# A change to a kernel

A Trainium2 kernel in raw Bass. Each change is traced through the code before it is run; then its result is given, and at the end why.

## The inputs

From the reference program:

~~~python
kernel_name = 'mk_xattn_ffn_d1_seqx_r8_776fa1'
_drawn_inputs = setup_inputs
def setup_inputs(seed: int=0):
    np.random.seed(seed)
    _w = jnp.asarray
    def _rec_inputs():
        import jax
        import jax.numpy as jnp
        _rk = jax.random.key(seed)
        x = 7.22e-05 + 1 * jax.random.normal(jax.random.fold_in(_rk, 1), (16, 128, 256), jnp.float32)
        _lenS = 128 - jax.random.randint(jax.random.fold_in(_rk, 7), (16,), 0, max(1, 128 // 4) + 1, jnp.int32)
        _lenS2 = 128 - jax.random.randint(jax.random.fold_in(_rk, 8), (16,), 0, max(1, 128 // 4) + 1, jnp.int32)
        _ctx_512P = jax.random.normal(jax.random.fold_in(_rk, 11), (16, 16, 64), jnp.float32)
        _ctx_512c = jax.random.dirichlet(jax.random.fold_in(_rk, 511), 0.3 * jnp.ones((16,), jnp.float32), (16, 128))
        _ctx_512t = jnp.einsum('bsk,bkd->bsd', _ctx_512c, _ctx_512P)
        _ctx_512t = _ctx_512t * jax.lax.rsqrt(jnp.mean(jnp.square(_ctx_512t)) + 1e-12) * 0.953939
        ctx_512 = -0.000514642 + 1.00011 * (_ctx_512t + 0.3 * jax.random.normal(jax.random.fold_in(_rk, 611), (16, 128, 64), jnp.float32))
        return (x, ctx_512)
    x, ctx_512 = _rec_inputs()
    def _L0_xattn_setup():
        import jax, jax.numpy as jnp
        import numpy as np
        import math
        NUM_Q_HEADS = 32
        NUM_KV_HEADS = 8
        key = jax.random.key(seed)
        k1, k2, k3 = jax.random.split(key, 3)
        B, S, E = (2, 256, 256)
        kv_E = NUM_KV_HEADS * (E // NUM_Q_HEADS)
        q = jax.random.normal(k1, (B, S, E), dtype=jnp.float32)
        k = jax.random.normal(k2, (B, S, kv_E), dtype=jnp.float32)
        v = jax.random.normal(k3, (B, S, kv_E), dtype=jnp.float32)
        return {'q': q, 'k': k, 'v': v}
    _L0_xattn_all = _L0_xattn_setup()
    _L0_xattn_in = {k: v for k, v in _L0_xattn_all.items() if k in ()}
    del _L0_xattn_all
    def _L0_ffn_setup():
        import jax, jax.numpy as jnp
        import numpy as np
        NUM_ACT = 2
        key = jax.random.key(seed)
        k1, k2, k3, k4, k5 = jax.random.split(key, 5)
        B, S, D, I, E = (4, 64, 256, 512, 8)
        x = jax.random.normal(k1, (B, S, D), dtype=jnp.float32)
        gate_w = jax.random.normal(k2, (E, D), dtype=jnp.float32) * 0.02
        w1 = jax.random.normal(k3, (E, I, D), dtype=jnp.float32) * 0.02
        w2 = jax.random.normal(k4, (E, D, I), dtype=jnp.float32) * 0.02
        w3 = jax.random.normal(k5, (E, I, D), dtype=jnp.float32) * 0.02
        return {'x': x, 'gate_w': gate_w, 'w1': w1, 'w2': w2, 'w3': w3}
    _L0_ffn_all = _L0_ffn_setup()
    _L0_ffn_in = {k: v for k, v in _L0_ffn_all.items() if k in ('gate_w', 'w1', 'w2', 'w3')}
    del _L0_ffn_all
    return {'x': x, 'ctx_512': ctx_512, 'L0_ffn_gate_w': _L0_ffn_in['gate_w'], 'L0_ffn_w1': _L0_ffn_in['w1'], 'L0_ffn_w2': _L0_ffn_in['w2'], 'L0_ffn_w3': _L0_ffn_in['w3']}
def setup_inputs(seed=0):
    import zlib
    import numpy as np
    out = dict(_drawn_inputs(seed))
    spreads = {}
    factors = {'L0_ffn_gate_w': 5.254, 'L0_ffn_w1': 4.615, 'L0_ffn_w2': 4.568, 'L0_ffn_w3': 4.567}
    for name, (base, spread) in spreads.items():
        noise = np.random.default_rng([zlib.crc32(name.encode()), seed]).standard_normal(out[name].shape)
        drawn = base * np.exp(spread * noise) if base else spread * noise
        out[name] = jnp.asarray(drawn.astype(out[name].dtype))
    for name, factor in factors.items():
        out[name] = (out[name] * factor).astype(out[name].dtype)
    return out
~~~

## The kernel

This version passes the check below. Parts that the changes do not touch are left out, as marked.

~~~python
from contextlib import ExitStack
import concourse.bass as bass
from concourse import mybir
from concourse.bass import IndirectOffsetOnAxis
ALU = mybir.AluOpType
ACT = mybir.ActivationFunctionType
AX = mybir.AxisListType
F32 = mybir.dt.float32
BF16 = mybir.dt.bfloat16
F32R = mybir.dt.float32r
I32 = mybir.dt.int32
U32 = mybir.dt.uint32
P = 128
B, D, KV, G, HD = 16, 256, 8, 4, 8
H = KV * G
T = B * P
E, F, TOPK = 8, 512, 2
KC, FC = D // P, F // P
# ... lines 19 to 24 left out
QUAD = 4
STRIP = P // QUAD
# ... lines 27 to 39 stand in the diff
def constants():
    import numpy as np
# ... lines 42 to 51 left out
def build(nc, x, kT, v, gateT, w1T, w3T, w2T, cf, ci, out):
# ... lines 53 to 55 left out
    with ExitStack() as ctx:
# ... lines 57 to 59 left out
        def sb1(name, shape, dt=F32):
            return attention.enter_context(nc.sbuf_tensor(name, shape, dt))
        def sem(name):
            return ctx.enter_context(nc.semaphore(name))
        def sems(name, n):
            return [sem(f"{name}{i}") for i in range(n)]
        w2 = sb("w2", [P, E * FC * D])
        gate = sb("gate", [P, KC, E])
        cst = sb("cst", [P, C_END])
        tok_id = sb("tok_id", [P, B + 1], I32)
        ident = cst[:, C_ID:C_ID + P]
        identb = sb("identb", [P, P], BF16)
        trib = sb("trib", [P, P], BF16)
        onesb = sb("onesb", [P, P], BF16)
# ... lines 74 to 94 left out
        kst = sb1("kst", [P, KR, KV * P], BF16)
# ... lines 96 to 108 left out
        x2 = sb1("x2", [P, 2, D])
        stat1 = sb1("stat1", [P, B, 6])
        mv1 = sb1("mv1", [P, B, 2])
        rs1 = sb1("rs1", [P, 5, B])
# ... lines 113 to 119 stand in the diff
        topi = sb1("topi", [P, 2, 8], U32)
        topf = sb1("topf", [P, 2, TOPK])
        hot = sb1("hot", [P, 2, TOPK, E])
        hotb = sb1("hotb", [P, 2, E], BF16)
        seen = sb1("seen", [P, 2, E], BF16)
        dlt = sb1("dlt", [P, 3, 2])
# ... lines 126 to 130 left out
        whi = sb("whi", [P, 2, E * KC * F], F32R)
# ... lines 132 to 139 left out
        bank = [ctx.enter_context(nc.psum_tensor(f"bank{i}", [P, 512], F32)) for i in range(8)]
# ... lines 141 to 143 left out
        ps_a, ps_b = bank[6], bank[7]
        ps_h1, ps_h3 = bank[0:2], bank[2:4]
        ps_g, ps_y, ps_x = bank[4], bank[5], bank[6]
        in_id, in_small, in_k = sem("in_id"), sem("in_small"), sem("in_k")
        in_w13, in_w2 = sems("in_w13", 2), sem("in_w2")
        in_x, in_res, in_v = sems("in_x", XR), sems("in_res", 2), sems("in_v", VR)
# ... lines 150 to 160 stand in the diff
        neg_step, negT_ready, negT_read = sem("neg_step"), sem("negT_ready"), sem("negT_read")
        e_ready, exp_done, pv_done = sem("e_ready"), sem("exp_done"), sem("pv_done")
        oT_read, y_ready, y_step = sem("oT_read"), sem("y_ready"), sem("y_step")
        x2_ready, row_copied, tok_put = sem("x2_ready"), sem("row_copied"), sem("tok_put")
        xT2_ready, xT2_read, lg_ready, route = sem("xT2_ready"), sem("xT2_read"), sem("lg_ready"), sem("route")
        w_exp, w_step = sem("w_exp"), sem("w_step")
# ... lines 167 to 173 stand in the diff
        ROUTE, POS, DST, TABLE = 9, 3, 1, 14
        R_LG, R_TOP, R_DLT, R_IDX, R_IDF, R_HOT = 1, 3, 4, 6, 7, 8
# ... lines 176 to 183 stand in the diff
        ROLLED = (NT - FIRST - 1) // RING
        def tile_loop(engine, tile):
# ... lines 186 to 203 left out
        def _(sp):
            def load_x(b):
                if b >= XR:
                    sp.wait_ge(norm1, b - XR + 1)
                sp.dma_start(xin[:, b % XR, :], x[b * P:(b + 1) * P, :]).then_inc(in_x[b % XR], 16)
# ... lines 209 to 232 left out
            def write_q(b):
                sp.wait_ge(q_last, b + 1)
                sp.dma_start(qparts_d[b].rearrange("c j p s -> p (c j) s"),
                             qp[:, b % 2].rearrange("p c j s -> p (c j) s"))\
                    .then_inc(qparts_out[b % 2], 16)
            def stack_q(b):
# ... lines 239 to 247 left out
            def lay_neg(b):
                sp.wait_ge(negT_read, b + 1)
                if b >= QR:
                    sp.wait_ge(e_ready, 8 * (b - QR + 1))
# ... lines 252 to 259 stand in the diff
                    sp.wait_ge(in_w13[n % 2], 16 * (n // 2))
                sp.dma_start(w13[:, w, c:c + E * KC * F // W_PIECES],
                             (w1T, w3T)[w][:, c:c + E * KC * F // W_PIECES]).then_inc(in_w13[n % 2], 16)
# ... lines 263 to 266 left out
            for b in range(4):
                load_x(b)
            store_k(0, 1, 0, 3)
            store_k(1, 3, 3, 2)
# ... lines 271 to 285 stand in the diff
                    load_w13(2 * i)
                    load_w13(2 * i + 1)
                elif 4 <= i < 12:
# ... lines 289 to 302 stand in the diff
            pad_experts(sp, 0)
            sp.wait_ge(table, TABLE)
            def load_tile(j, u, r4):
# ... lines 306 to 312 stand in the diff
                    sp.wait_ge(xT_ready, j - RING + 1)
# ... lines 314 to 317 left out
        def _(pool):
# ... lines 319 to 324 left out
            def add_res(b):
                pool.wait_ge(y_step, 2 * b + 2)
                pool.wait_ge(in_res[b % 2], 16 * (b // 2 + 1))
                if b >= 2:
                    pool.wait_ge(x2_out[b % 2], 16 * (b // 2))
# ... lines 330 to 358 stand in the diff
                def then(ins):
                    n[0] += 1
                    ins.then_inc(done, 1)
                    pool.wait_ge(done, n[0])
                for _ in range(2):
# ... lines 364 to 366 left out
                    then(pool.tensor_tensor(f, f, h, ALU.mult))
                    then(pool.tensor_scalar(f, f, 15 / 8, None, ALU.add))
                    then(pool.tensor_tensor(y, y, f, ALU.mult))
                then(pool.tensor_tensor(nm, mv[:, lo:hi, 0], y, ALU.mult))
# ... lines 371 to 380 stand in the diff
                    pool.wait_ge(qparts_out[b % 2], 16 * (b // 2))
# ... lines 382 to 414 stand in the diff
            def add_out(j, r4):
                pool.wait_ge(y2_read, j + 1)
                pool.wait_ge(meta_done, j + 1)
                pool.indirect_dma_start(
                    out, IndirectOffsetOnAxis(ap=meta[:, r4, 0:1].bitcast(I32), axis=0),
                    ys[:, r4, :], None, compute_op=ALU.add).then_inc(added[r4], 16)
                pool.wait_ge(added[r4], ring_count(j, r4) + 16)
            for j in range(NT):
                add_out(j, j % RING)
# ... lines 424 to 435 stand in the diff
            def score_group(b, g):
                if g == 0:
                    pe.wait_ge(qst_in[b % QR], 16 * len(RUNS) * (b // QR + 1))
                    pe.wait_ge(kst_in[b % KR], 16 * (b // KR + 1))
# ... lines 440 to 449 left out
            def neg_transpose(b, ranked):
# ... lines 451 to 470 left out
            def pv(b, r):
# ... lines 472 to 481 left out
            def y_transpose(b, routed):
# ... lines 483 to 485 left out
                if routed >= 0:
                    pe.wait_ge(route, ROUTE * routed + R_LG)
                for g in range(G):
# ... lines 489 to 558 stand in the diff
                if not known_below(j, 1):
                    pe.wait_ge(xhi_done, j)
                    pe.wait_ge(xlo_done, j)
                for c in range(KC):
# ... lines 563 to 608 left out
        def _(act):
# ... lines 610 to 623 left out
            def q_part1(b):
                act.wait_ge(qT_ready, b + 1)
                if b >= 2:
                    act.wait_ge(qparts_out[b % 2], 16 * (b // 2))
                act.activation(qp[:, b % 2, :, 0, :], ps_a[:, 0:D].rearrange("p (c s) -> p c s", c=KC), ACT.Copy).then_inc(q_part, 1)
            def q_part2(b):
                act.wait_ge(q_res, b + 1)
                act.activation(qp[:, b % 2, :, 1, :], qres[:, :, :], ACT.Copy).then_inc(q_part, 1)
            def copy_oT(b):
                act.wait_ge(pv_done, ROUNDS * (b + 1))
                if b >= 1:
# ... lines 635 to 644 stand in the diff
                if b >= 2:
                    act.wait_ge(neg_in[(b - 2) % QR], 16 * ((b - 2) // QR + 1))
# ... lines 647 to 653 stand in the diff
                if r >= QR:
                    act.wait_ge(pv_done, ROUNDS * B)
                elif r >= 0:
                    act.wait_ge(e_ready, 8 * (max(b for b in range(B) if b % QR == r) + 1))
# ... lines 658 to 721 stand in the diff
                if not known_below(j, 2):
                    act.wait_ge(h3_ready, j - 1)
                act.activation(xhi[:, u, :], ps_x[:, 0:D], ACT.Copy).then_inc(xhi_done, 1)
# ... lines 725 to 748 left out
        def _(dve):
# ... lines 750 to 753 left out
            def stats1(b):
                dve.wait_ge(in_x[b % XR], 16 * (b // XR + 1))
                stats(b, xin[:, b % XR, :], stat1[:, b, :], mv1[:, b, :], ln1)
            def stats2(b):
                dve.wait_ge(x2_ready, b + 1)
                stats(b, x2[:, b % 2, :], stat2[:, b, :], mv2[:, b, :], ln2)
            def guess(rs, mv, lo, hi, n, done):
                dve.tensor_scalar(rs[:, 0, lo:hi], mv[:, lo:hi, 1], EPS, None, ALU.add).then_inc(done, 1)
                dve.wait_ge(done, 2 * n + 1)
                dve.tensor_scalar(rs[:, 1, lo:hi].bitcast(I32), rs[:, 0, lo:hi].bitcast(I32), -0.5,
                                  float(0x5F3759DF), ALU.mult, ALU.add).then_inc(done, 1)
            def guess_rows(n):
# ... lines 766 to 777 stand in the diff
                    dve.wait_ge(done, n[0])
                for _ in range(2):
                    then(dve.tensor_tensor(h, y, y, ALU.mult))
                    then(dve.tensor_tensor(h, h, v, ALU.mult))
# ... lines 782 to 785 left out
            def q_residual1(b):
                dve.wait_ge(q_part, 2 * b + 1)
                if b >= 1:
                    dve.wait_ge(q_last, b)
                dve.tensor_tensor(qres[:, :, :], ps_a[:, 0:D].rearrange("p (c s) -> p c s", c=KC),
                                  qp[:, b % 2, :, 0, :], ALU.subtract).then_inc(q_res, 1)
            def maxima(b, g):
                dve.wait_ge(s_ready, 8 * b + g + 1)
                dve.tensor_reduce(negm[:, b % 2, g * G:(g + 1) * G],
                                  ps_s[(8 * b + g) % 3][:, :].rearrange("p (h t) -> p h t", h=G), AX.X, ALU.max,
                                  negate=True).then_inc(max_done, 1)
# ... lines 797 to 811 left out
            def normalise(b, k):
# ... lines 813 to 824 left out
            def read_logits(p):
                n = ROUTE * p
                dve.wait_ge(lg_ready, p + 1)
                dve.tensor_copy(lg[:, :, :].rearrange("p u e -> p (u e)"), ps_b[:, 0:2 * E]).then_inc(route, 1)
                dve.wait_ge(route, n + R_LG)
                dve.max(top[:, 0, :], lg[:, 0, :]).then_inc(route, 1)
                dve.max(top[:, 1, :], lg[:, 1, :]).then_inc(route, 1)
            def choose(p):
# ... lines 833 to 841 left out
            def mark(p):
                n = ROUTE * p
                dve.wait_ge(route, n + R_IDF)
                if p >= 1:
                    dve.wait_ge(pos_step, POS * (p - 1) + 2)
                dve.tensor_tensor(hot[:, :, :, :].rearrange("p u k e -> p (u k) e"),
                                  cst[:, None, C_IOTA:C_IOTA + E].broadcast_to((P, 2 * TOPK, E)),
                                  topf[:, :, :].rearrange("p u k -> p (u k)")[:, :, None]
# ... lines 850 to 872 stand in the diff
                dve.tensor_tensor(dst[:, :], ps_b[:, 0:E], cst[:, C_BASE:C_BASE + E], ALU.add).then_inc(table, DST)
            def place(p):
                n = POS * p
                dve.wait_ge(rank_ready, p + 1)
                dve.tensor_tensor(pos[:, :, :], ps_a[:, 0:2 * E].rearrange("p (u e) -> p u e", u=2),
                                  cst[:, None, C_BASE:C_BASE + E].broadcast_to((P, 2, E)), ALU.add)\
                    .then_inc(pos_step, 1)
                dve.wait_ge(pos_step, n + 1)
                dve.tensor_tensor(posk[:, :, :, :], hot[:, :, :, :],
# ... lines 882 to 963 stand in the diff
                ins.then_inc(table, 1)
# ... lines 965 to 975 left out
            link(dve.tensor_reduce(tx[:, :], gn[:, :, :], AX.X, ALU.add))
            link(dve.tensor_tensor(tx[:, :], tiles, tx[:, :], ALU.subtract))
            link(dve.tensor_scalar(ta[:, :], te[:, :], float(REGION), None, ALU.mult))
# ... lines 979 to 985 stand in the diff
                if not known_below(j, RING):
                    dve.wait_ge(added[r4], ring_count(j, r4))
                dve.tensor_copy(meta[:, r4, :], xs[:, r4, D:D + 2]).then_inc(meta_done, 1)
# ... lines 989 to 1015 left out
def kernel(x, ctx_512, L0_ffn_gate_w, L0_ffn_w1, L0_ffn_w2, L0_ffn_w3):
# ... lines 1017 to 1023 left out
    def lay_values(c):
        strips = np.zeros((T, KV, STRIP), np.float32)
        for k, kv in enumerate(KV_AT):
            first = k // QUAD * HALF
# ... lines 1028 to 1050 left out
~~~

## The check

Each version is built for the chip and then run in the instruction-level simulator with its race detector on. The run must end, and the outputs must be finite and agree with the reference within bounds. A version can fail by a data race, a semaphore race, a deadlock, NaN or inf, wrong values, a read of memory that it has not written, or a refusal by the build. The simulator fills memory that was never written with NaN and refuses most reads of bytes that still belong to an earlier tile. The race detector takes semaphore waits and drains, with what follows from them, as order. Queue order serves between TensorE's matmuls and transposes, except in the row-tile case below; on another engine it does not order a compute instruction's write after an earlier compute instruction's read, whatever the distance. It also counts as data races, when nothing orders them, two engines on one PSUM bank and 32-partition quadrant, reads included; two matmuls from different row tiles of one tiling mode into one bank and quadrant; and two Pool instructions in which different Q7 cores both read or both write the same 16 partitions, the cores being counted from each operand's start partition. A wait on an engine's compute instruction covers its earlier compute instructions. Most reads of SBUF or PSUM bytes last written under another tensor's name are refused, padding included.

## Change 1, to the kernel above

~~~diff
--- before.py
+++ after.py
@@ -27,13 +27,17 @@
 ROUNDS = KV // QUAD
 HALF = STRIP // ROUNDS
 KV_AT = [2 * (k % QUAD) + k // QUAD for k in range(KV)]
-XR, KR, VR, QR = 8, 4, 3, 3
-PAIRS = B // 2
+XR, KR, VR, QR = 8, 4, 3, 4
 GROUPS = [(0, 1), (1, 4), (4, 8), (8, 12), (12, 16)]
+UNITS = [(b, b + 2) for b in range(0, B - 2, 2)] + [(B - 2, B - 1), (B - 1, B)]
+LAST = len(UNITS) - 1
+def rows_gone(p):
+    return sum(16 * TOPK * (hi - lo) for lo, hi in UNITS[p % 2:p + 1:2])
+PAIR_OF_ONES = 1 + 0x3F80 / 2 ** 23
 FILL = (1, 0, 1, 1, 1, 0, 1, 1)
 REGION = T + P
 RW = D + 2
-SPLIT, EARLY = 512, 11
+SPLIT, EARLY, BY_POOL = 512, 5, 8
 NT = (TOPK * T + E * (P - 1)) // P
 RING = 4
 C_ID, C_TRI, C_ONE, C_IOTA, C_BASE, C_TILE, C_END = 0, 128, 256, 384, 392, 400, 400 + NT
@@ -113,7 +117,7 @@
         stat2 = sb1("stat2", [P, B, 6])
         mv2 = sb1("mv2", [P, B, 2])
         rs2 = sb1("rs2", [P, 5, B])
-        rows = sb1("rows", [P, 2, TOPK, RW])
+        rows = sb1("rows", [P, 4, TOPK, RW])
         xn2T = sb1("xn2T", [P, 2, KC, P])
         lg = sb1("lg", [P, 2, E])
         top = sb1("top", [P, 2, 8])
@@ -150,11 +154,11 @@
         kstack_out, kst_in = sem("kstack_out"), sems("kst_in", KR)
         qparts_out, qst_in = sems("qparts_out", 2), sems("qst_in", QR)
         neg_in = sems("neg_in", QR)
-        x2_out, rows_out = sems("x2_out", 2), sem("rows_out")
+        x2_out, rows_out = sems("x2_out", 2), sems("rows_out", 2)
         pad_row, pads_out = sem("pad_row"), sem("pads_out")
         const_b, k_split, q_zero = sem("const_b"), sem("k_split"), sem("q_zero")
         ln1, ln2, guess1, guess2 = sem("ln1"), sem("ln2"), sem("guess1"), sem("guess2")
-        root0, root1, root2 = sem("root0"), sem("root1"), sem("root2")
+        root0, root1, root2, root3 = sem("root0"), sem("root1"), sem("root2"), sem("root3")
         norm1, norm2, q_last = sem("norm1"), sem("norm2"), sem("q_last")
         qT_ready, q_part, q_res = sem("qT_ready"), sem("q_part"), sem("q_res")
         s_ready, max_done = sem("s_ready"), sem("max_done")
@@ -167,7 +171,7 @@
         seen_ready, rank_ready, pos_step = sem("seen_ready"), sem("rank_ready"), sem("pos_step")
         cnt_ready, table = sem("cnt_ready"), sem("table")
         xs_in = sems("xs_in", RING)
-        hi_done, lo_early, lo_late = sem("hi_done"), sem("lo_early"), sem("lo_late")
+        hi_done, lo_pool, lo_late = sem("hi_done"), sem("lo_pool"), sem("lo_late")
         xT_ready, xhi_done, xlo_done, h1_ready, h3_ready = sem("xT_ready"), sem("xhi_done"), sem("xlo_done"), sem("h1_ready"), sem("h3_ready")
         sil_done, g_done, gT_ready, gT_read = sem("sil_done"), sem("g_done"), sem("gT_ready"), sem("gT_read")
         y2_ready, y2_read, meta_done, added = sem("y2_ready"), sem("y2_read"), sem("meta_done"), sems("added", RING)
@@ -176,8 +180,7 @@
         ROOT0, ROOT = 11, 14
         W_PIECES = 8
         N_SPLIT = 2 * E * KC * F // SPLIT
-        HI_ORDER = [*range(EARLY), *range(EARLY + 4, EARLY + 12), *range(EARLY, EARLY + 4), *range(EARLY + 12, N_SPLIT)]
-        LATE = N_SPLIT - EARLY
+        LATE = N_SPLIT - BY_POOL
         def split_column(m):
             return m // (N_SPLIT // 2), (m % (N_SPLIT // 2)) * SPLIT
         FIRST = RING + 1
@@ -252,8 +255,10 @@
                 sp.dma_start(qst[NEG_ROW:P, b % QR, :, :],
                              negT[:, b % 2, :]).then_inc(neg_in[b % QR], 16)
             def copy_rows(p):
-                sp.wait_ge(norm2, 2 * p + 2)
-                sp.dma_start(rows[:, :, 1, 0:D], rows[:, :, 0, 0:D]).then_inc(row_copied, 16)
+                lo, hi = UNITS[p]
+                sp.wait_ge(norm2, hi)
+                first, last = lo % 4, lo % 4 + hi - lo
+                sp.dma_start(rows[:, first:last, 1, 0:D], rows[:, first:last, 0, 0:D]).then_inc(row_copied, 16)
             def load_w13(n):
                 w, c = n // W_PIECES, n % W_PIECES * (E * KC * F // W_PIECES)
                 if n >= 2:
@@ -271,15 +276,17 @@
             store_k(2, 4, 5, 1)
             for b in range(4, XR):
                 load_x(b)
-            for i in range(-3, B + 2):
-                if 0 <= i + 2 < B:
-                    stack_q(i + 2)
-                if i + 3 < B:
+            write_q(0)
+            load_x(XR)
+            for i in range(-3, B + 1):
+                if 0 <= i + 3 < B:
+                    stack_q(i + 3)
+                if 0 <= i + 3 < B:
                     load_k(i + 3)
-                if i + XR + 3 < B:
-                    load_x(i + XR + 3)
                 if 0 <= i + 1 < B:
                     load_v(i + 1)
+                if 0 <= i + 1 < B:
+                    lay_neg(i + 1)
                 if 0 <= i < B:
                     load_res(i)
                 if 0 <= i < 4:
@@ -289,14 +296,16 @@
                     load_w13(i + 4)
                 if 4 <= i < 4 + W_PIECES:
                     load_w2(i - 4)
-                if i % 2 == 1 and i >= 3:
+                if i + XR + 4 < B:
+                    load_x(i + XR + 4)
+                if i + 4 < B:
+                    write_q(i + 4)
+                if i % 2 == 1 and 3 <= i < B:
                     copy_rows((i - 3) // 2)
-                if 0 <= i + 3 < B:
-                    write_q(i + 3)
-                if 0 <= i + 1 < B:
-                    lay_neg(i + 1)
                 if 0 <= i - 1 < B:
                     store_x2(i - 1)
+            copy_rows(LAST - 1)
+            copy_rows(LAST)
             sp.wait_ge(pad_row, 3)
             sp.dma_start(out[T:T + P, :], pad[:, 0:D]).then_inc(pads_out, 16)
             sp.dma_start(slots_d[E * REGION:E * REGION + P, :], pad[:, :]).then_inc(pads_out, 16)
@@ -306,7 +315,8 @@
                 r = sp.value_load(row0[0:1, bass.ds(j, 1)], min_val=0, max_val=E * REGION)
                 if known_below(j, 1):
                     sp.wait_ge(pads_out, 16 * (E + 2))
-                    sp.wait_ge(rows_out, 64 * PAIRS)
+                    for p in (LAST - 1, LAST):
+                        sp.wait_ge(rows_out[p % 2], rows_gone(p))
                     for v_ in range(2):
                         sp.wait_ge(x2_out[v_], 16 * B // 2)
                 if not known_below(j, RING):
@@ -330,29 +340,31 @@
                     pool.wait_ge(norm2, b - 1)
                 pool.tensor_tensor(x2[:, b % 2, :], att[:, :], xres[:, b % 2, :], ALU.add).then_inc(x2_ready, 1)
             def put_tokens(p):
-                if p >= 1:
-                    pool.wait_ge(rows_out, 64 * p)
-                pool.tensor_copy(rows[:, :, :, D:D + 1].rearrange("p u k o -> p u (k o)").bitcast(I32),
-                                 tok_id[:, 2 * p:2 * p + 2, None].broadcast_to((P, 2, TOPK))).then_inc(tok_put, 1)
+                lo, hi = UNITS[p]
+                if 2 <= p < LAST:
+                    pool.wait_ge(rows_out[p % 2], rows_gone(p - 2))
+                held = rows[:, lo % 4:lo % 4 + hi - lo, :, D:D + 1].rearrange("p u k o -> p u (k o)")
+                pool.tensor_copy(held.bitcast(I32), tok_id[:, lo:hi, None].broadcast_to((P, hi - lo, TOPK)))\
+                    .then_inc(tok_put, 1)
             def add_seen(p):
                 pool.wait_ge(route, ROUTE * (p + 1))
                 if p >= 1:
                     pool.wait_ge(rank_ready, p)
-                pool.wait_ge(seen_ready, 2 * p + 1)
-                pool.tensor_tensor(seen[:, (p + 1) % 2, :], seen[:, p % 2, :], hotb[:, 0, :], ALU.add)\
-                    .then_inc(seen_ready, 1)
-                pool.wait_ge(seen_ready, 2 * p + 2)
-                pool.tensor_tensor(seen[:, (p + 1) % 2, :], seen[:, (p + 1) % 2, :], hotb[:, 1, :], ALU.add)\
-                    .then_inc(seen_ready, 1)
+                lo, hi = UNITS[p]
+                for b in range(lo, hi):
+                    pool.wait_ge(seen_ready, b + 1)
+                    pool.tensor_tensor(seen[:, (p + 1) % 2, :], seen[:, (p + (b > lo)) % 2, :], hotb[:, b - lo, :],
+                                       ALU.add).then_inc(seen_ready, 1)
             def scatter(p):
+                lo, hi = UNITS[p]
                 pool.wait_ge(pos_step, POS * (p + 1))
                 pool.wait_ge(row_copied, 16 * (p + 1))
                 pool.wait_ge(w_step, 3 * (p + 1))
                 pool.wait_ge(tok_put, p + 1)
-                for n in range(2 * TOPK):
+                for n in range((hi - lo) * TOPK):
                     pool.indirect_dma_start(
                         slots_d, IndirectOffsetOnAxis(ap=slot[:, p % 2, n:n + 1], axis=0),
-                        rows[:, n // TOPK, n % TOPK, :], None).then_inc(rows_out, 16)
+                        rows[:, lo % 4 + n // TOPK, n % TOPK, :], None).then_inc(rows_out[p % 2], 16)
             def root(rs, mv, lo, hi, n, done):
                 v, y, h, f, nm = (rs[:, c, lo:hi] for c in range(5))
                 n = [ROOT * n]
@@ -371,10 +383,10 @@
                 then(pool.tensor_scalar(nm, nm, -1.0, None, ALU.mult))
             def root_rows(n):
                 pool.wait_ge(guess1, 2 * (n + 1))
-                root(rs1, mv1, *GROUPS[n], n - 1, root1)
-            def root_pair(p):
+                root(rs1, mv1, *GROUPS[n], n - 2, root1)
+            def root_unit(p):
                 pool.wait_ge(guess2, 2 * (p + 1))
-                root(rs2, mv2, 2 * p, 2 * p + 2, p, root2)
+                root(rs2, mv2, *UNITS[p], p, root2)
             def q_residual2(b):
                 pool.wait_ge(q_part, 2 * b + 2)
                 if b >= 2:
@@ -382,33 +394,43 @@
                 pool.tensor_tensor(qp[:, b % 2, :, 2, :], qres[:, :, :], qp[:, b % 2, :, 1, :], ALU.subtract)\
                     .then_inc(q_last, 1)
             def split_lo(n):
-                w, c = split_column(HI_ORDER[n])
+                w, c = split_column(n)
                 pool.wait_ge(hi_done, n + 1)
                 pool.tensor_tensor(wlo[:, w, c:c + SPLIT], w13[:, w, c:c + SPLIT],
-                                   whi[:, w, c:c + SPLIT], ALU.subtract).then_inc(lo_early, 1)
-            root_rows(1)
+                                   whi[:, w, c:c + SPLIT], ALU.subtract).then_inc(lo_pool, 1)
+            q_residual2(0)
+            q_residual2(1)
+            root_rows(2)
             pool.wait_ge(pad_row, 1)
             pool.wait_ge(in_small, 32)
             pool.tensor_copy(pad[:, D:D + 1].bitcast(I32), tok_id[:, B:B + 1]).then_inc(pad_row, 2)
-            for i in range(-3, B + 3):
-                if i == -3:
-                    q_residual2(0)
-                    root_rows(2)
-                if i % 2 == 1 and 3 <= i < B + 2:
-                    root_pair((i - 3) // 2)
+            for i in range(-2, B):
+                if i % 2 == 1 and i >= 3:
+                    root_unit((i - 3) // 2)
                     put_tokens((i - 3) // 2)
-                if i == 2 or i == 6:
-                    root_rows(3 + i // 6)
-                if 1 <= i <= EARLY:
-                    split_lo(i - 1)
-                if -3 < i and i + 3 < B:
-                    q_residual2(i + 3)
-                if i % 2 == 0 and 4 <= i < B + 2:
+                if i == 1 or i == 5:
+                    root_rows(3 + i // 5)
+                if 3 <= i < 3 + EARLY:
+                    split_lo(i - 3)
+                if i >= B - 3:
+                    split_lo(EARLY + i - B + 3)
+                if i + 4 < B:
+                    q_residual2(i + 4)
+                if i % 2 == 0 and i >= 4:
                     add_seen((i - 4) // 2)
                 if 0 <= i - 1 < B:
                     add_res(i - 1)
                 if i % 2 == 0 and i >= 4:
                     scatter((i - 4) // 2)
+            root_unit(LAST - 1)
+            put_tokens(LAST - 1)
+            add_seen(LAST - 2)
+            add_res(B - 1)
+            scatter(LAST - 2)
+            put_tokens(LAST)
+            add_seen(LAST - 1)
+            scatter(LAST - 1)
+            scatter(LAST)
             pool.wait_ge(pads_out, 16 * (E + 2))
             for u in range(2):
                 pool.wait_ge(x2_out[u], 16 * B // 2)
@@ -424,12 +446,14 @@
         @block.tensor
         def _(pe):
             pe.wait_ge(in_id, 16)
-            def q_transpose(b):
+            def q_transpose(b, ranked):
                 pe.wait_ge(norm1, b + 1)
                 if b >= 3:
                     pe.wait_ge(negT_read, b - 2)
                 elif b >= 1:
                     pe.wait_ge(q_res, b)
+                if ranked >= 0:
+                    pe.wait_ge(pos_step, POS * ranked + 1)
                 for c in range(KC):
                     m = pe.transpose(ps_a[:, c * P:(c + 1) * P], xn1[:, b % 2, c * P:(c + 1) * P], ident)
                 m.then_inc(qT_ready, 1)
@@ -489,70 +513,84 @@
                     m = pe.transpose(ps_b[:, g * P:(g + 1) * P], oT[:, g * P:(g + 1) * P], ident)
                 m.then_inc(y_ready, 1)
             def x2_transpose(p, shown):
-                pe.wait_ge(norm2, 2 * p + 2)
+                lo, hi = UNITS[p]
+                pe.wait_ge(norm2, hi)
                 pe.wait_ge(y_step, 2 * shown + 2)
-                for u in range(2):
+                if p == LAST:
+                    pe.wait_ge(route, ROUTE * (p - 1) + R_LG)
+                for b in range(lo, hi):
                     for c in range(KC):
-                        m = pe.transpose(ps_b[:, (u * KC + c) * P:(u * KC + c + 1) * P],
-                                         rows[:, u, 0, c * P:(c + 1) * P], ident)
+                        m = pe.transpose(ps_b[:, ((b - lo) * KC + c) * P:((b - lo) * KC + c + 1) * P],
+                                         rows[:, b % 4, 0, c * P:(c + 1) * P], ident)
                 m.then_inc(xT2_ready, 1)
             def logits(p):
                 pe.wait_ge(xT2_read, p + 1)
                 if p == 0:
                     pe.wait_ge(in_small, 32)
-                for u in range(2):
+                lo, hi = UNITS[p]
+                for u in range(hi - lo):
                     for c in range(KC):
                         m = pe.matmul(ps_b[:, u * E:(u + 1) * E], xn2T[:, u, c, :], gate[:, c, :],
                                       start=(c == 0), stop=(c == KC - 1))
                 m.then_inc(lg_ready, 1)
             def ranks(p, turned, negated):
+                lo, hi = UNITS[p]
                 pe.wait_ge(route, ROUTE * (p + 1))
-                pe.wait_ge(seen_ready, 2 * p + 1)
+                pe.wait_ge(seen_ready, lo + 1)
                 if turned >= 0:
                     pe.wait_ge(q_res, turned + 1)
                 if negated >= 0:
                     pe.wait_ge(negT_read, negated + 1)
                 if p >= 1:
                     pe.wait_ge(pos_step, POS * (p - 1) + 1)
-                pe.matmul(ps_a[:, 0:E], trib[:, :], hotb[:, 0, :], start=True, stop=False)
-                pe.matmul(ps_a[:, 0:E], onesb[:, :], seen[:, p % 2, :], start=False, stop=True)
-                pe.matmul(ps_a[:, E:2 * E], trib[:, :], hotb[:, 1, :], start=True, stop=False)
-                pe.matmul(ps_a[:, E:2 * E], onesb[:, :], hotb[:, 0, :], start=False, stop=False)
-                pe.matmul(ps_a[:, E:2 * E], onesb[:, :], seen[:, p % 2, :], start=False, stop=True)\
-                    .then_inc(rank_ready, 1)
-            for i in range(-3, B + 1):
+                for u in range(hi - lo):
+                    held = ps_a[:, u * E:(u + 1) * E]
+                    pe.matmul(held, trib[:, :], hotb[:, u, :], start=True, stop=False)
+                    if u == 1:
+                        pe.matmul(held, onesb[:, :], hotb[:, 0, :], start=False, stop=False)
+                    m = pe.matmul(held, onesb[:, :], seen[:, p % 2, :], start=False, stop=True)
+                m.then_inc(rank_ready, 1)
+            for b in range(3):
+                q_transpose(b, -1)
+            for i in range(-2, B):
+                unit = (i - 4) // 2 if i % 2 == 0 else -1
                 for k in range(KV):
                     if 0 <= i < B:
                         e_products(i, k)
-                    if k == 0 and 0 <= i + 3 < B:
-                        q_transpose(i + 3)
-                    if k < 4 and 0 <= i + 1 < B:
-                        score_group(i + 1, k + 4)
-                    if k >= 4 and 0 <= i + 2 < B:
-                        score_group(i + 2, k - 4)
+                    if k == 0 and unit >= 0:
+                        logits(unit)
+                    if 0 <= i + 2 < B:
+                        score_group(i + 2, k)
                     if k == 1 and 0 <= i - 1 < B:
                         pv(i - 1, 1)
+                    if k == 1 and 0 <= i + 1 < B:
+                        neg_transpose(i + 1, (i - 5) // 2 if i % 2 == 1 else -1)
+                    if k == 2 and 3 <= i + 4 < B:
+                        q_transpose(i + 4, -1)
                     if k == 3 and 0 <= i - 1 < B:
-                        y_transpose(i - 1, (i - 4) // 2 if i % 2 == 0 else -1)
-                    if k == 4 and i % 2 == 0 and i >= 4:
-                        ranks((i - 4) // 2, min(i + 3, B - 1), i if i + 3 >= B and i < B else -1)
+                        y_transpose(i - 1, unit)
                     if k == 5 and 0 <= i < B:
                         pv(i, 0)
-                    if k == 5 and 0 <= i + 1 < B:
-                        neg_transpose(i + 1, (i - 4) // 2 if i % 2 == 0 else -1)
+                    if k == 6 and unit >= 0:
+                        ranks(unit, min(i + 4, B - 1), min(i + 1, B - 1))
                     if k == 6 and i % 2 == 1 and i >= 3:
                         x2_transpose((i - 3) // 2, i - 1)
-                    if k == 7 and i % 2 == 1 and i >= 3:
-                        logits((i - 3) // 2)
-            x2_transpose(PAIRS - 1, B - 1)
-            logits(PAIRS - 1)
-            ranks(PAIRS - 1, -1, -1)
-            for n, held in enumerate((seen[:, (PAIRS - 1) % 2, :], hotb[:, 0, :], hotb[:, 1, :])):
-                m = pe.matmul(ps_b[:, 0:E], onesb[:, :], held, start=(n == 0), stop=(n == 2))
+            logits(LAST - 2)
+            pv(B - 1, 1)
+            y_transpose(B - 1, LAST - 2)
+            ranks(LAST - 2, -1, -1)
+            x2_transpose(LAST - 1, B - 1)
+            logits(LAST - 1)
+            ranks(LAST - 1, -1, -1)
+            x2_transpose(LAST, B - 1)
+            logits(LAST)
+            ranks(LAST, -1, -1)
+            for n, held in enumerate((seen[:, LAST % 2, :], hotb[:, 0, :])):
+                m = pe.matmul(ps_b[:, 0:E], onesb[:, :], held, start=(n == 0), stop=(n == 1))
             m.then_inc(cnt_ready, 1)
             pe.wait_ge(table, TABLE)
             pe.wait_ge(in_w2, 16 * W_PIECES)
-            pe.wait_ge(lo_early, EARLY)
+            pe.wait_ge(lo_pool, BY_POOL)
             pe.wait_ge(lo_late, LATE)
             def tile_transpose(j, r4):
                 pe.wait_ge(xs_in[r4], ring_count(j, r4) + 16)
@@ -635,10 +673,11 @@
                     act.wait_ge(y_ready, b)
                 act.activation(oT[:, :], ps_o[:, :], ACT.Copy).then_inc(oT_read, 1)
             def copy_x2T(p):
+                n = (UNITS[p][1] - UNITS[p][0]) * D
                 act.wait_ge(xT2_ready, p + 1)
                 if p >= 1:
                     act.wait_ge(lg_ready, p)
-                act.activation(xn2T[:, :, :, :].rearrange("p u c s -> p (u c s)"), ps_b[:, :], ACT.Copy)\
+                act.activation(xn2T[:, :, :, :].rearrange("p u c s -> p (u c s)")[:, 0:n], ps_b[:, 0:n], ACT.Copy)\
                     .then_inc(xT2_read, 1)
             def copy_negT(b):
                 act.wait_ge(negT_ready, b + 1)
@@ -647,7 +686,7 @@
                 act.activation(negT[:, b % 2, :], ps_a[0:3 * H, 0:P // 2].bitcast(BF16), ACT.Copy)\
                     .then_inc(negT_read, 1)
             def split_hi(n):
-                m = HI_ORDER[n]
+                m = n
                 w, c = split_column(m)
                 piece, r = m // 2, (m - EARLY) // 4
                 act.wait_ge(in_w13[piece % 2], 16 * (piece // 2 + 1))
@@ -658,64 +697,79 @@
                 act.activation(whi[:, w, c:c + SPLIT], w13[:, w, c:c + SPLIT], ACT.Copy).then_inc(hi_done, 1)
             def normal1(b):
                 n = [lo <= b < hi for lo, hi in GROUPS].index(True)
-                if n == 0:
-                    act.wait_ge(root0, ROOT0)
+                if n < 2:
+                    act.wait_ge(root0, ROOT0 * (n + 1))
                 else:
-                    act.wait_ge(root1, ROOT * n)
+                    act.wait_ge(root1, ROOT * (n - 1))
                 if b >= 2:
                     act.wait_ge(qT_ready, b - 1)
                 act.activation(xn1[:, b % 2, :].rearrange("p (c d h) -> p c h d", c=KC, d=HD),
                                xin[:, b % XR, :].rearrange("p (c h d) -> p c h d", c=KC, d=HD),
                                ACT.Identity, scale=rs1[:, 1, b:b + 1], bias=rs1[:, 4, b:b + 1]).then_inc(norm1, 1)
             def normal2(b):
-                p = b // 2
-                act.wait_ge(root2, ROOT * (p + 1))
-                if p >= 1:
-                    act.wait_ge(rows_out, 64 * p)
-                    act.wait_ge(xT2_ready, p)
-                act.activation(rows[:, b % 2, 0, 0:D], x2[:, b % 2, :], ACT.Identity, scale=rs2[:, 1, b:b + 1],
+                p = min(b // 2, B // 2 - 1 + b % 2)
+                if b == B - 1:
+                    act.wait_ge(root3, ROOT0)
+                else:
+                    act.wait_ge(root2, ROOT * (p + 1))
+                if 2 <= p < LAST:
+                    act.wait_ge(rows_out[p % 2], rows_gone(p - 2))
+                    act.wait_ge(xT2_ready, p - 1)
+                act.activation(rows[:, b % 4, 0, 0:D], x2[:, b % 2, :], ACT.Identity, scale=rs2[:, 1, b:b + 1],
                                bias=rs2[:, 4, b:b + 1]).then_inc(norm2, 1)
             def weight_exp(p):
                 act.wait_ge(route, ROUTE * p + R_DLT)
                 if p >= 1:
                     act.wait_ge(w_step, 3 * p)
-                act.activation(dlt[:, 1, :], dlt[:, 0, :], ACT.Exp).then_inc(w_exp, 1)
+                n = UNITS[p][1] - UNITS[p][0]
+                act.activation(dlt[:, 1, 0:n], dlt[:, 0, 0:n], ACT.Exp).then_inc(w_exp, 1)
             normal1(0)
-            late = [*range(EARLY, N_SPLIT)]
-            for i in range(-3, B + 1):
+            q_part1(0)
+            q_part2(0)
+            normal1(1)
+            q_part1(1)
+            q_part2(1)
+            normal1(2)
+            todo = [*range(EARLY, N_SPLIT)]
+            for i in range(-2, B):
                 for k in range(KV):
                     if 0 <= i < B:
                         exps(i, k)
-                    if k == 0 and 1 <= i <= EARLY:
-                        split_hi(i - 1)
-                    if k == 1 and 0 <= i + 3 < B:
-                        q_part1(i + 3)
+                    if k == 0 and 2 <= i < 2 + EARLY:
+                        split_hi(i - 2)
+                    if k == 2 and 0 <= i + 1 < B:
+                        copy_negT(i + 1)
                     if k == 2 and 0 <= i - 1 < B:
                         copy_oT(i - 1)
-                    if k == 2 and i % 2 == 0 and i >= 4:
+                    if k == 3 and i + 4 < B:
+                        q_part1(i + 4)
+                    if k == 3 and i % 2 == 0 and i >= 4:
                         weight_exp((i - 4) // 2)
-                    if k == 3 and 0 <= i + 3 < B:
-                        q_part2(i + 3)
                     if k in (3, 4) and i % 2 == 1 and i >= 3:
                         normal2(i - 3 + k - 3)
-                    if k == 5 and 0 <= i + 1 < B:
-                        copy_negT(i + 1)
-                    if k == 6 and 0 <= i + 4 < B:
-                        normal1(i + 4)
+                    if k == 5 and i + 4 < B:
+                        q_part2(i + 4)
+                    if k == 6 and i + 5 < B:
+                        normal1(i + 5)
                     if k == 7 and i % 2 == 1 and i >= 3:
                         copy_x2T((i - 3) // 2)
-                    if k >= 2 and i == B and late:
-                        split_hi(late.pop(0))
-            for _ in range(6):
-                split_hi(late.pop(0))
+                    if k % 2 == 1 and i >= B - 3:
+                        split_hi(todo.pop(0))
+            copy_oT(B - 1)
+            weight_exp(LAST - 2)
             normal2(B - 2)
+            split_hi(todo.pop(0))
+            copy_x2T(LAST - 1)
+            for _ in range(4):
+                split_hi(todo.pop(0))
+            weight_exp(LAST - 1)
             normal2(B - 1)
-            split_hi(late.pop(0))
-            copy_x2T(PAIRS - 1)
-            split_hi(late.pop(0))
-            split_hi(late.pop(0))
-            weight_exp(PAIRS - 1)
-            for n in late:
+            split_hi(todo.pop(0))
+            copy_x2T(LAST)
+            split_hi(todo.pop(0))
+            split_hi(todo.pop(0))
+            weight_exp(LAST)
+            for n in todo:
                 split_hi(n)
             def copy_xhi(j, u):
                 act.wait_ge(xT_ready, j + 1)
@@ -766,12 +820,13 @@
                 lo, hi = GROUPS[n]
                 dve.wait_ge(ln1, 2 * hi)
                 guess(rs1, mv1, lo, hi, n, guess1)
-            def guess_pair(p):
-                dve.wait_ge(ln2, 4 * (p + 1))
-                guess(rs2, mv2, 2 * p, 2 * p + 2, p, guess2)
-            def root(rs, mv, lo, hi, done):
+            def guess_unit(p):
+                lo, hi = UNITS[p]
+                dve.wait_ge(ln2, 2 * hi)
+                guess(rs2, mv2, lo, hi, p, guess2)
+            def root(rs, mv, lo, hi, first, done):
                 v, y, h, f, nm = (rs[:, c, lo:hi] for c in range(5))
-                n = [0]
+                n = [first]
                 def then(ins):
                     n[0] += 1
                     ins.then_inc(done, 1)
@@ -850,23 +905,25 @@
                                   .broadcast_to((P, 2 * TOPK, E)), ALU.is_equal).then_inc(route, 1)
                 dve.wait_ge(route, n + R_HOT)
                 if p >= 1:
-                    dve.wait_ge(seen_ready, 2 * p + 1)
+                    dve.wait_ge(seen_ready, UNITS[p][0] + 1)
                     dve.wait_ge(rank_ready, p)
                 dve.tensor_tensor(hotb[:, :, :], hot[:, :, 0, :], hot[:, :, 1, :], ALU.add).then_inc(route, 1)
             def split_lo(n):
-                w, c = split_column(HI_ORDER[n])
+                w, c = split_column(n)
                 dve.wait_ge(hi_done, n + 1)
                 dve.tensor_tensor(wlo[:, w, c:c + SPLIT], w13[:, w, c:c + SPLIT],
                                   whi[:, w, c:c + SPLIT], ALU.subtract).then_inc(lo_late, 1)
             def weigh(p):
+                lo, hi = UNITS[p]
+                held = rows[:, lo % 4:lo % 4 + hi - lo]
                 dve.wait_ge(w_exp, p + 1)
-                if p >= 1:
-                    dve.wait_ge(rows_out, 64 * p)
-                dve.tensor_scalar(dlt[:, 2, :], dlt[:, 1, :], 1.0, None, ALU.add).then_inc(w_step, 1)
+                if 2 <= p < LAST:
+                    dve.wait_ge(rows_out[p % 2], rows_gone(p - 2))
+                dve.tensor_scalar(dlt[:, 2, 0:hi - lo], dlt[:, 1, 0:hi - lo], 1.0, None, ALU.add).then_inc(w_step, 1)
                 dve.wait_ge(w_step, 3 * p + 1)
-                dve.reciprocal(rows[:, :, 0, D + 1], dlt[:, 2, :]).then_inc(w_step, 1)
+                dve.reciprocal(held[:, :, 0, D + 1], dlt[:, 2, 0:hi - lo]).then_inc(w_step, 1)
                 dve.wait_ge(w_step, 3 * p + 2)
-                dve.tensor_tensor(rows[:, :, 1, D + 1], dlt[:, 1, :], rows[:, :, 0, D + 1], ALU.mult)\
+                dve.tensor_tensor(held[:, :, 1, D + 1], dlt[:, 1, 0:hi - lo], held[:, :, 0, D + 1], ALU.mult)\
                     .then_inc(w_step, 1)
             def pad_rows():
                 dve.wait_ge(cnt_ready, 1)
@@ -882,82 +939,107 @@
                                   pos[:, :, None, :].broadcast_to((P, 2, TOPK, E)), ALU.mult).then_inc(pos_step, 1)
                 dve.wait_ge(pos_step, n + 2)
                 if p >= 2:
-                    dve.wait_ge(rows_out, 64 * (p - 1))
+                    dve.wait_ge(rows_out[p % 2], rows_gone(p - 2))
                 with nc.allow_low_precision(reason="slot numbers are whole and below 2**24"):
                     dve.tensor_reduce(slot[:, p % 2, :], posk[:, :, :, :].rearrange("p u k e -> p (u k) e"),
                                       AX.X, ALU.add).then_inc(pos_step, 1)
             dve.memset(onesb[:, :], 1.0).then_inc(const_b, 1)
-            dve.memset(kst[:, :, :], 1.0).then_inc(const_b, 1)
+            dve.memset(kst[:, :, :].rearrange("p r n -> p (r n)").bitcast(F32), PAIR_OF_ONES).then_inc(const_b, 1)
             stats1(0)
             guess_rows(0)
             dve.wait_ge(guess1, 2)
-            root(rs1, mv1, 0, 1, root0)
+            root(rs1, mv1, 0, 1, 0, root0)
             dve.wait_ge(k_split, 1)
             dve.tensor_tensor(kres, kin, kp[:, 0, :], ALU.subtract).then_inc(k_split, 1)
+            dve.wait_ge(in_id, 16)
+            dve.tensor_copy(identb[:, :], ident).then_inc(const_b, 1)
+            dve.tensor_copy(trib[:, :], cst[:, C_TRI:C_TRI + P]).then_inc(const_b, 1)
             for b in range(1, 4):
                 stats1(b)
             dve.wait_ge(k_split, 3)
             dve.tensor_tensor(kp[:, 2, :], kres, kp[:, 1, :], ALU.subtract).then_inc(k_split, 1)
             guess_rows(1)
-            dve.wait_ge(in_id, 16)
-            dve.tensor_copy(identb[:, :], ident).then_inc(const_b, 1)
-            dve.tensor_copy(trib[:, :], cst[:, C_TRI:C_TRI + P]).then_inc(const_b, 1)
             q_residual1(0)
+            dve.wait_ge(guess1, 4)
+            root(rs1, mv1, 1, 4, ROOT0, root0)
+            q_residual1(1)
             for b in range(4, 8):
                 stats1(b)
             guess_rows(2)
-            for i in range(-3, B + 1):
-                even = i % 2 == 0 and i >= 4
+            for i in range(-2, B):
+                unit = (i - 4) // 2 if i % 2 == 0 else -1
                 if 0 <= i + 1 < B:
-                    maxima(i + 1, 4)
-                if even:
-                    read_logits((i - 4) // 2)
-                if 0 <= i + 1 < B:
-                    maxima(i + 1, 5)
-                if even:
-                    choose((i - 4) // 2)
-                if -1 <= i and i + 9 < B:
-                    stats1(i + 9)
-                if 0 <= i + 1 < B:
-                    maxima(i + 1, 6)
-                if 0 < i + 3 < B:
-                    q_residual1(i + 3)
-                if even:
-                    mark((i - 4) // 2)
-                if 0 <= i + 1 < B:
-                    maxima(i + 1, 7)
                     for k in range(4):
                         neg_split(i + 1, k)
+                if 0 <= i + 2 < B:
+                    maxima(i + 2, 0)
+                if unit >= 0:
+                    read_logits(unit)
+                if 0 <= i + 2 < B:
+                    maxima(i + 2, 1)
+                if unit >= 0:
+                    choose(unit)
+                if 0 <= i + 2 < B:
+                    maxima(i + 2, 2)
+                if unit >= 0:
+                    mark(unit)
+                if -2 <= i and i + 10 < B:
+                    stats1(i + 10)
+                if 0 <= i + 2 < B:
+                    maxima(i + 2, 3)
+                if 2 <= i + 4 < B:
+                    q_residual1(i + 4)
                 if 0 <= i - 1 < B:
                     normalise(i - 1, 0)
                 if 0 <= i + 2 < B:
-                    maxima(i + 2, 0)
+                    maxima(i + 2, 4)
                 if 0 <= i - 1 < B:
                     normalise(i - 1, 1)
-                if even:
-                    weigh((i - 4) // 2)
+                if unit >= 0:
+                    weigh(unit)
                 if 0 <= i + 2 < B:
-                    maxima(i + 2, 1)
-                if even:
-                    place((i - 4) // 2)
-                if i == 2 or i == 6:
-                    guess_rows(3 + i // 6)
+                    maxima(i + 2, 5)
+                if i == 1 or i == 5:
+                    guess_rows(3 + i // 5)
                 if 0 <= i + 2 < B:
-                    maxima(i + 2, 2)
+                    maxima(i + 2, 6)
                 if 0 <= i - 1 < B:
                     stats2(i - 1)
                 if i % 2 == 0 and i >= 2:
-                    guess_pair((i - 2) // 2)
+                    guess_unit((i - 2) // 2)
+                if i == B - 1:
+                    guess_unit(LAST - 1)
+                if unit >= 0:
+                    place(unit)
                 if 0 <= i + 2 < B:
-                    maxima(i + 2, 3)
-            for n in range(EARLY, EARLY + 7):
-                split_lo(n)
-            read_logits(PAIRS - 1)
-            choose(PAIRS - 1)
-            mark(PAIRS - 1)
+                    maxima(i + 2, 7)
+                if i >= B - 2:
+                    for n in range(4 * (i - B + 2), 4 * (i - B + 3)):
+                        split_lo(BY_POOL + n)
+            read_logits(LAST - 2)
+            choose(LAST - 2)
+            mark(LAST - 2)
+            normalise(B - 1, 0)
+            normalise(B - 1, 1)
+            weigh(LAST - 2)
+            place(LAST - 2)
+            stats2(B - 1)
+            guess_unit(LAST)
+            dve.wait_ge(guess2, 2 * LAST + 2)
+            root(rs2, mv2, B - 1, B, 0, root3)
+            read_logits(LAST - 1)
+            choose(LAST - 1)
+            mark(LAST - 1)
+            weigh(LAST - 1)
+            place(LAST - 1)
+            split_lo(BY_POOL + 8)
+            split_lo(BY_POOL + 9)
+            read_logits(LAST)
+            choose(LAST)
+            mark(LAST)
             pad_rows()
-            place(PAIRS - 1)
-            weigh(PAIRS - 1)
+            place(LAST)
+            weigh(LAST)
             step = [DST]
             def link(ins):
                 step[0] += 1
@@ -979,7 +1061,7 @@
             link(dve.scalar_tensor_tensor(ta[:, :], tx[:, :], float(P), ta[:, :], ALU.mult, ALU.add))
             link(dve.tensor_scalar(row0[:, :], ta[:, :], float(E * REGION), None, ALU.min))
             link(dve.tensor_scalar(texp[:, :], te[:, :], float(E - 1), None, ALU.min))
-            for n in range(EARLY + 7, N_SPLIT):
+            for n in range(BY_POOL + 10, N_SPLIT):
                 split_lo(n)
             def copy_meta(j, r4):
                 dve.wait_ge(xs_in[r4], ring_count(j, r4) + 16)
~~~

### Trace

1. Hunks in order.
- Constants: QR 3→4; PAIRS replaced by UNITS: seven units (b, b+2) for b=0..12, then (14,15), (15,16); LAST=8. `rows_gone`, PAIR_OF_ONES, EARLY 5, BY_POOL 8.
- `rows` grows to four tile slots; `rows_out` becomes two semaphores; `root3` and `lo_pool` added; HI_ORDER dropped, LATE = N_SPLIT − 8.
- SP: copy_rows by unit, new loop order, final copy_rows(7), copy_rows(8), load_tile waits.
- Pool: put_tokens, add_seen, scatter, root_unit, split_lo, new loop and tail.
- PE: q_transpose, x2_transpose, logits, ranks by unit; neg_transpose moved; new tail and count matmuls.
- ACT: copy_x2T, normal1, normal2, weight_exp, loop, tail.
- DVE: guess_unit, root with `first`, weigh, place, `kst` memset through F32, loop and tail.

2. Unit counts. N_SPLIT = 2·8·2·512/512 = 32, LATE = 24. DVE split_lo: i=14 gives 8..11, i=15 gives 12..15, then 16, 17, then range(18, 32): 4+4+2+14 = 24. Pool: i=3..7 gives 0..4, i=13, 14, 15 gives 5, 6, 7: 8 increments of `lo_pool`. The PE waits 8 and 24, so both are met.

3. ACT split_hi: i=2..6 gives 0..4; todo = 5..31. Odd k for i=13, 14, 15 pops 12 (5..16), then 1, 4, 1, 2 pops (17..24), then 25..31. Is w13 loaded far enough? The loads end by iteration 11, and `load_w13` reuses parity semaphores with `in_w13[n % 2], 16 * (n // 2)`. Piece = m//2 runs 0..15, in order. No reuse of the buffer is needed.

4. rows_gone. p even: p=0 gives 64, p=2 128, p=4 192, p=6 256, p=8 288. p odd: 64, 128, 192, then p=7 adds 32 for 224. Scatter(p) increments `rows_out[p%2]` 16 per DMA, 4 for pairs and 2 for singles, which agrees. Slots: unit p uses lo%4: 0, 2, 0, 2, 0, 2, 0; unit 7 (lo 14) slot 2; unit 8 (lo 15) slot 3. Unit 7 has p odd with p-2=5, slots 2 and 3: waits are `2 <= p < LAST`, so it waits rows_gone(5)=192. Unit 8 takes slot 3, whose previous user was also unit 5. For ACT, normal2(14) precedes normal2(15) and waited on unit 5 already, with p = min(7, 7+0)=7. For b=15, p = min(7, 8) = 7, and b==B-1 waits root3 and then 192 again. Pool put_tokens(8) follows put_tokens(7); weigh(8) follows weigh(7) with its wait. All covered on their own engines.
`slot[:, p%2, n]`: place(p) with p ≥ 2 waits rows_gone(p−2) on its parity. Place(8) waits 256, which is unit 6's total. Closed.

5. Semaphore race on `rows_out[p%2]`: can scatter(p) increments meet a wait on rows_gone(p−2)? Scatter(p) on Pool needs pos_step of place(p), and place(p) waits rows_gone(p−2). So unit p's increments follow p−2's full total. Waits elsewhere (normal2, weigh, put_tokens) precede the scatter by norm2→row_copied, w_step and tok_put. These close it.

6. normal2 and the transpose: the b-side `xT2_ready, p-1` asks that unit p−2 has been transposed. Units p−2 = 5 for p=7: xT2_ready 6. Good. SP copy of rows for unit p−2 precedes scatter(p−2), hence covered by rows_out.
For b=15, unit 8's xn2T and rows slot 3: unit 7 does not touch it. Closed.

7. root2 counts: ROOT = 14 per unit, root_unit(0..6) in loop i=3..15, then root_unit(7). normal2(14) waits 14·8 =112. Normal: p=b//2. Unit 8 through DVE `root(rs2, mv2, B-1, B, 0, root3)`, ROOT0=11 waited. DVE root(…, 1, 4, ROOT0, root0) gives 22, and normal1 group 1 waits 22. Pool root_rows(n) uses n−2 as base, and normal1 waits ROOT·(n−1): n=2→14, n=4→42. Pool calls root_rows(2), (3), (4). i=5: 3+5//5=4; i=1: 3. DVE guess_rows(3), (4) likewise, guess1 2(n+1). Closed.

8. guess2: guess_unit(p) for i=2..14 gives 0..6, i=15 gives 7, tail gives 8: `done 2n+1` runs in order. It waits ln2 ≥ 2·hi; the previous version waited 4(p+1), that is 2 per tile. Unit 7 at i=15 needs tile 14: stats2(14) is at i=15 before it. Unit 6 at i=14 needs tile 13: stats2(13), closed.

9. x2 lifetime: add_res(b) for b≥2 waits norm2 b−1 and x2_out. add_res(15) in the Pool tail waits norm2 ≥ 14 (tile 13). normal2(13) comes at i=15, k=4 and needs root_unit(6), on Pool at i=15. Fine. add_res(14) at Pool i=15 needs norm2 ≥ 13, that is normal2(12) at ACT i=15, k=3. root_unit(6) precedes it. stats2(14) on DVE i=15 waits x2_ready 15. Closed in order.

10. Single-tile units: `hot`, `hotb`, `lg`, `top` keep two halves. read_logits copies `ps_b[:, 0:2 * E]` for units 7 and 8, where logits(p) writes columns 0..7 only. What do columns 8..15 hold? x2_transpose(7) wrote ps_b 0:256 (one tile, 2 chunks), finite fp32. Those columns are the transpose's data, written. choose and mark then make a junk hot row for u=1 of `hotb[:, 1]`. Readers: add_seen loops only lo..hi, ranks loops hi−lo, cnt uses hotb[:,0]. place reads `ps_a[:, 0:2 * E]` with columns 8..15 written earlier by ranks(6) or older: finite. Slot columns 2, 3 unused by scatter. Could junk overflow? dlt u=1 is finite; Exp covers 0:n only. Closed.

11. Count: expected total = seen + hotb. seen[:, 8%2] after add_seen(7) holds tiles 0..14, since add_seen(p) writes (p+1)%2. The first b reads p%2, the second reads (p+1)%2. For p=7 it writes slot 0, from slot 1. LAST%2 = 0. hotb[:,0] is tile 15. seen_ready is 1 initially plus 15 = 16; ranks(8) waits lo+1 = 16 from add_seen(7), b=14. mark(8) waits UNITS[8][0]+1=16. Closed.

12. ps_b order: logits(unit) now sits at i even, k=0, and reads xn2T after copy_x2T at i odd, k=7. y_transpose(i−1, unit) waits R_LG of the unit. x2_transpose(8) in the tail waits `ROUTE * (p - 1) + R_LG`=64. For p=7, y_transpose(15, 6) already waited route 55, and `y_step` 32 covers normalise. Count matmuls overwrite ps_b 0:8 after ranks(8) waits route 81. Closed.

13. ps_a: q_transpose(i+4) at k=2 comes after neg_transpose(i+1) at k=1: `negT_read, b-2` with b=i+4 gives i+2, i.e. copy_negT(i+1). neg_transpose(i+1, ranked) for odd i carries (i−5)//2, the last ranked unit, so place has read; the interior is left out. After neg_transpose at even i, q_transpose passes ranked −1. ranks(unit) at k=6 waits q_res i+5 and negT_read i+2. qres for q_transpose(b): neg waits q_res in unseen lines. For b=1, 2 it waits q_res b.

14. Start-up. q_transpose(2) waits q_res 2; DVE q_residual1(1) is before the loop. DVE i=−2 does maxima(0, 0..3) then q_residual1(2). PE runs score_group(0, k) at i=−2. Scores use three banks `(8 * b + g) % 3`, freed by maxima. Closed. SP: write_q(0), load_x(8) waits norm1 1; at i=−3, stack_q(0), load_x(9) waits norm1 2, write_q(1). DVE's stats1(8) sits at i=−2. ACT normal1(3) at i=−2, k=6, is then followed by load_x(11) at i=−1. lay_neg(0) at SP i=−1 follows load_x(10), write_q(2) from i=−2; write_q(2) waits q_last 3, Pool q_residual2(2) at i=−2, after root_rows(2). Closed.

15. stack_q(i+3) against QR=4: at i=1 stack_q(4) reuses slot 0, needing e products of tile 0 (unseen wait presumably on e_ready 8·1). SP at i=1 then waits for ACT/PE iteration 0 to finish. lay_neg(4) comes at i=3. PE i=2, k=0 scores tile 4; its q was stacked at SP i=1. Closed. ACT zeroing of qst uses `e_ready` guards for r<QR: `max(b…)`, all four tiles 12..15; the later QR size is generic.

16. Memset: kst viewed as F32, value 1+0x3F80/2^23 has bits 0x3F803F80, both halves bf16 1.0. Row width KV·P=1024 bf16 is even; merging r, n is contiguous. Space: rows adds 2·2·258·4 = 4128 bytes; qst adds a slot of [P, ·, ·] bf16 whose shape is left out, so the total cannot be formed.

17. Tail cycles. PE: logits(6) ← copy_x2T(6) at ACT i=15. ACT copy_oT(15) ← pv. weight_exp(6) ← choose(6). DVE weigh, place(6) ← ranks(6). Pool: root_unit(7) ← guess_unit(7); put_tokens(7) waits rows_gone(5): scatter(5) was Pool i=14, closed. add_res(15) ← normalise(15). scatter(6) ← copy_rows(6), which SP issues at i=15 before store_x2(14). SP i=16: store_x2(15). ACT normal2(14) ← root2 112. Then normal2(15) ← root3, DVE after stats2(15), place(6). weight_exp(7) before it needs logits(7) ← copy_x2T(7). DVE root3 precedes read_logits(7). Acyclic.

18. Weighing. The riskiest new access is the four-slot `rows` reuse, closed by `rows_out[p % 2], rows_gone(p - 2)`; the deadlock walk also closes. Residual risk lies in SBUF space and left-out bodies. The forecast is a pass.

Verdict before the run: it passes the check (chance of passing: 69 in 100).

### Result

The version failed with a semaphore race.

~~~text
SemaphoreRace: SP (I-409) increments semaphore 169:row_copied from 112 to 128 and is not ordered after Pool (I-1307)'s wait for it >= 112, which can be met by SP (I-403) (incremented it to 112) and also by this update: on hardware the wait may pass after either.
~~~

## Trying a fix

`copy_rows(p)` adds 16 to `row_copied`, so SP I-403, reaching 112, is `copy_rows(6)`, and SP I-409, going from 112 to 128, is `copy_rows(7)`. Pool I-1307's wait for 112 is the one in `scatter(6)`. In the loop `scatter(p)` precedes `root_unit(p + 1)`, on which `normal2` and the next copy depend. The new tail puts `root_unit(LAST - 1)` before `scatter(LAST - 2)`. Then `normal2(B - 2)` brings `norm2` to 15 and `copy_rows(7)` may run before the Pool's wait. Nothing orders it after copy 6's completion either, since SP issues it without waiting for that. `copy_rows(8)` has the same gap against the waits for 112 and 128. Each copy must follow the earlier copies' full count; waiting in `copy_rows` covers both and keeps the Pool's tail order.

~~~diff
--- before.py
+++ after.py
@@ -258,4 +258,6 @@
                 lo, hi = UNITS[p]
                 sp.wait_ge(norm2, hi)
+                if p >= 1:
+                    sp.wait_ge(row_copied, 16 * p)
                 first, last = lo % 4, lo % 4 + hi - lo
                 sp.dma_start(rows[:, first:last, 1, 0:D], rows[:, first:last, 0, 0:D]).then_inc(row_copied, 16)
~~~

Copy p is now issued only after `row_copied` reaches 16p, so its increments follow all those counted by `scatter(p - 1)` and earlier scatters. SP waits there only for its own earlier copies, which need nothing SP issues later, so no cycle arises. On `rows_out`, `place(p)` already orders `scatter(p)` after the total of p - 2. No tensor or increment is added. The remaining risk is a later fault in the one-tile units or the new tail that this race hid. Chance of passing: 82 in 100.

The patched version passed the check.

The run confirms that the `row_copied` race is gone with nothing behind it in the check; the patched version was not run on a chip. This is a cure. It gives up the overlap of copies 6, 7 and 8. "Each copy must follow the earlier copies' full count" is too strong: being ordered after Pool's wait is enough, and copies 1 to 6 had that, so the added wait is redundant for them.

## Why change 1 failed

An increment that a wait does not count is safe if it follows the wait, or follows the increments that the wait counted. Before the change the first held everywhere: `normal2` waited `rows_out, 64 * p`, the whole of the previous scatter, and that scatter had already passed its `row_copied` wait. `rows_gone(p - 2)` took this chain away. For units 1 to 6 the Pool's own order, `scatter(p - 1)` before `root_unit(p)`, still gave the first. The new tail puts `root_unit(7)` before `scatter(6)`, and unit 8 takes its root from DVE, so both lost it.

A chip could be harmed. The Trainium skill's DMA page says that two DMAs in flight on one semaphore can meet a wait before the first has landed, since each engine posts its own increment. `scatter(6)` could then send stale rows (not run).

The trace in hindsight. Step 5 asked the right question of the wrong semaphore: "can scatter(p) increments meet a wait on rows_gone(p−2)?" It named `row_copied` only as a link in that argument. Step 17 wrote that `scatter(6) ← copy_rows(6)` and found the walk acyclic, which settles deadlock but not whether `copy_rows(7)` may raise the same semaphore first. Following `copy_rows(7)` back through `norm2`, `root2` and `rows_out[1]` leads to nothing after Pool's wait in `scatter(6)`.

The pair `copy_rows(8)` and `scatter(7)` was open as well: `norm2` ≥ 16 comes through `root3`, which DVE finishes before `place(7)`, for which `scatter(7)` waits first. In the patched version the wait in `copy_rows` closes both.

The counts in steps 2, 4 and 7 hold, but they bear on other semaphores. Three side remarks are false without bearing on the failure. Step 5 has every `normal2` wait on `rows_gone(p - 2)` precede `scatter(p)`. For tile 15 `normal2` takes p = 7, and nothing orders `scatter(7)` after `normal2(15)`'s wait; it is safe because `place(7)` waits for the counted 192 first. Step 15 calls the `max(b for b in range(B) if b % QR == r)` guards a zeroing of `qst`, but they stand in `split_hi`, before it writes `whi`. Step 6 says that unit 7 does not touch unit 8's `xn2T`, but `copy_x2T` writes the same first 256 columns for both, and its wait on `lg_ready` orders them.

To carry over. When a change loosens a buffer-reuse wait from one unit back to two, check every DMA semaphore shared by successive units: the next unit's DMA must be ordered after the wait on the previous one, or after the increments which that wait counted, the peeled tail included.
